# A change to a kernel

A Trainium2 kernel in Tile for eight cores. Each change is traced through the code before it is run; then its result is given, and at the end why.

## The inputs

From the reference program:

~~~python
kernel_name = 'mk_xattn_seq_d1_seqx_r2_ba63a2'
~~~

The reference program's inputs, by name, type and shape, before any split over the cores:

~~~text
x: bfloat16 [16, 512, 512]
ctx_1024: bfloat16 [16, 77, 512]
mask_BxS_ff1: bfloat16 [16, 512]
L0_xattn_Wq: bfloat16 [512, 512]
L0_xattn_bq: bfloat16 [512]
L0_xattn_Wk: bfloat16 [512, 512]
L0_xattn_bk: bfloat16 [512]
L0_xattn_Wv: bfloat16 [512, 512]
L0_xattn_bv: bfloat16 [512]
L0_xattn_Wg: bfloat16 [1024, 512]
L0_xattn_bg: bfloat16 [512]
~~~

## The kernel

This version passes the check below.

~~~python
import concourse.bass as bass
from concourse import libnrt, mybir
from concourse.libnrt import PhysicalAddress, get_dma_mask_from_physical
from concourse.masks import make_identity
BF = mybir.dt.bfloat16
F32 = mybir.dt.float32
ALU = mybir.AluOpType
AF = mybir.ActivationFunctionType
AX = mybir.AxisListType
ET = mybir.EngineType
CORES = 8
ARMS = 128
B = 2
D = 512
KC = 4
L = 77
ORDER = """
QB WT0 eQB eWT0 WT1 WT2 eWT1 eWT2 WT3 CT eWT3 eCT M1a M1b BI eM1a K0 eBI eM1b T00 eK0 T01 eT00.ACT K1 eT01.DVE
KW0 eK1 T10 eKW0 T11 eT10.DVE V0 eT11.ACT S0 eV0 X0 S1 E0 AC0 X1 eAC0 N0 VG0 E1 W0 N1 KW1 eVG0 eW0 GB0 A0 eKW1
G0 MK H0 W1 A1 th0 eW1 G1 y0 H1 o0 V1 th1 A2 G2 y1 o1 H2 eV1 A3 th2 G3 y2 H3 o2 T20 th3 T21 VG1 eT20.DVE
eT21.ACT y3 o3 S2 eVG1 AC1 X2 T30 eAC1 GB1 eT30.DVE E2 T31 eT31.DVE N2 S3 W2 X3 eW2 E3 A4 G4 N3 H4 A5 th4 G5
y4 H5 o4 W3 th5 eW3 y5 A6 G6 o5 H6 A7 th6 G7 y6 H7 o6 th7 y7 o7
"""
SL = 64
WARM = 5
J = 4
SCALE = 1.0 / float(D) ** 0.5
def input_shard_spec():
    every = ("core_a", "core_b", "hbm")
    return {
        "x": (every, None, None),
        "ctx_1024": (every, None, None),
        "mask_BxS_ff1": (every, None),
    }
def _phys_of_logical():
    return {libnrt.physical_to_logical_core_id(k, 0): k for k in range(ARMS)}
def kernel(tc, ins, outs):
    nc = tc.nc
    x, ctx, mask = ins["x"], ins["ctx_1024"], ins["mask_BxS_ff1"]
    wq, wk, wv, wg = (ins["L0_xattn_W" + n] for n in "qkvg")
    bq, bk, bv, bg = (ins["L0_xattn_b" + n] for n in "qkvg")
    out = outs[0]
    with (
        tc.tile_pool(name="sb", bufs=1) as sb,
        tc.tile_pool(name="wk", bufs=3) as wkp,
        tc.tile_pool(name="ps_t", bufs=2, space=bass.MemoryType.PSUM) as ps_t,
        tc.tile_pool(name="ps_m", bufs=2, space=bass.MemoryType.PSUM) as ps_m,
        tc.tile_pool(name="ps_g", bufs=2, space=bass.MemoryType.PSUM) as ps_g,
        tc.tile_pool(name="ps_a", bufs=2, space=bass.MemoryType.PSUM) as ps_a,
        tc.manual_schedule(engines={ET.PE, ET.DVE, ET.Activation, ET.SP}),
    ):
        m1 = sb.tile([128, CORES, 5 * SL], BF, name="m1")
        big = sb.tile([128, CORES, B * J * D], BF, name="big")
        ctx_s = sb.tile([L, B, D], BF, name="ctx_s")
        wk_s = sb.tile([128, KC, D], BF, name="wk_s")
        wq_s = sb.tile([128, KC, D], BF, name="wq_s")
        wv_s = sb.tile([128, KC, D], BF, name="wv_s")
        wg1_s = sb.tile([128, KC, SL], BF, name="wg1_s")
        wg2_s = sb.tile([128, KC, D], BF, name="wg2_s")
        x_s = sb.tile([128, B, J, D], BF, name="x_s")
        bq_row = sb.tile([KC, 128], BF, name="bq_row")
        brow = sb.tile([2 * KC, 128], BF, name="brow")
        bg_s = sb.tile([128, SL], BF, name="bg_s")
        msk = sb.tile([128, B, J], BF, name="msk")
        mskf = sb.tile([128, B, J], F32, name="mskf")
        ident = sb.tile([128, 128], BF, name="ident")
        zero = sb.tile([128, D], BF, name="zero")
        act0 = sb.tile([128, 1], F32, name="act0")
        mean = sb.tile([128, 128], BF, name="mean")
        nc.vector.memset(zero[:], 0.0)
        nc.vector.memset(mean[:], 1.0 / 128)
        make_identity(nc, ident[:])
        rows = lambda w: w.rearrange("(k p) d -> p k d", p=128)
        xr = x.rearrange("b (p j) d -> p b j d", j=J)
        wgr = rows(wg)
        wqr = rows(wq)
        by_chunk = lambda b_: b_.rearrange("(c p) -> c p", p=128)
        nc.sync.dma_start(out=wq_s[:, :, :256], in_=wqr[:, :, :256])
        nc.sync.dma_start(out=bq_row[:], in_=by_chunk(bq))
        nc.sync.dma_start(out=wq_s[:, :, 256:], in_=wqr[:, :, 256:])
        nc.sync.dma_start(out=ctx_s[:], in_=ctx.rearrange("b k d -> k b d"))
        nc.sync.dma_start(out=wk_s[:], in_=rows(wk))
        nc.sync.dma_start(out=x_s[:, 0], in_=xr[:, 0])
        nc.sync.dma_start(out=wv_s[:], in_=rows(wv))
        nc.sync.dma_start(out=wg2_s[:], in_=wgr[:, KC:])
        late = [
            nc.sync.dma_start(out=x_s[:, 1], in_=xr[:, 1]),
            nc.sync.dma_start(out=msk[:], in_=mask.rearrange("b (p j) -> p b j", j=J)),
        ]
        pid = nc.scalar.partition_id()
        nc.scalar.dma_start(out=wg1_s[:], in_=wgr[:, :KC, bass.ds(pid * SL, SL)])
        nc.scalar.dma_start(out=bg_s[:], in_=bg[bass.ds(pid * SL, SL)].unsqueeze(0).to_broadcast([128, SL]))
        nc.scalar.dma_start(out=brow[:KC, :], in_=by_chunk(bk))
        nc.scalar.dma_start(out=brow[KC:, :], in_=by_chunk(bv))
        nc.scalar.activation(act0[:], zero[:, :1], AF.Exp)
        for _ in range(WARM):
            pw = ps_a.tile([128, D], F32, tag="a")
            nc.tensor.matmul(pw[:], lhsT=zero[:, :128], rhs=zero[:], start=True, stop=True)
        wqT = sb.tile([128, KC, D], BF, name="wqT")
        pay = sb.tile([128, 5 * SL], BF, name="pay")
        ctxT = sb.tile([128, KC, B * L], BF, name="ctxT")
        bcol = sb.tile([128, 2 * KC], F32, name="bcol")
        bqb = sb.tile([128, KC, 128], BF, name="bqb")
        kpT = [sb.tile([128, KC, L], BF, name=f"kpT{b}") for b in range(B)]
        vpT = [sb.tile([128, KC, L], BF, name=f"vpT{b}") for b in range(B)]
        ks = [sb.tile([128, 5, L], BF, name=f"ks{b}") for b in range(B)]
        vh = [sb.tile([L, D], BF, name=f"vh{b}") for b in range(B)]
        vga = [sb.tile([L, D], BF, name=f"vga{b}") for b in range(B)]
        vg = [sb.tile([L, D], BF, name=f"vg{b}") for b in range(B)]
        xT = [sb.tile([128, KC, 256], BF, name=f"xT{p}") for p in range(4)]
        wT = [sb.tile([L, 2, 128], BF, name=f"wT{p}") for p in range(4)]
        mx, ex, sm, soft, ths, ys = {}, {}, {}, {}, {}, {}
        pt = {}
        step = {}
        def define(f):
            step[f.__name__] = f
        def copy(eng, out, in_):
            (nc.scalar.copy if eng == "ACT" else nc.vector.tensor_copy)(out, in_)
        @define
        def WT(ec):
            p = pt["WT", ec] = ps_t.tile([128, KC, 128], BF, tag="t", name=f"WT{ec}")
            for cc in range(KC):
                nc.tensor.transpose(p[:, cc, :], wq_s[:, cc, ec * 128 : (ec + 1) * 128], ident[:])
        @define
        def eWT(ec):
            nc.vector.tensor_copy(wqT[:, ec, :], pt["WT", ec][:].rearrange("p k c -> p (k c)"))
        @define
        def QB():
            p = pt["QB"] = ps_t.tile([128, KC], BF, tag="t", name="QB")
            nc.tensor.transpose(p[:], bq_row[:], ident[:KC, :KC])
        @define
        def eQB():
            nc.vector.tensor_copy(bqb[:], pt["QB"][:].unsqueeze(2).to_broadcast([128, KC, 128]))
        @define
        def BI():
            p = pt["BI"] = ps_t.tile([128, 2 * KC], BF, tag="t", name="BI")
            nc.tensor.transpose(p[:], brow[:], ident[: 2 * KC, : 2 * KC])
        @define
        def eBI():
            nc.vector.tensor_scalar(bcol[:, :KC], pt["BI"][:, :KC], SCALE, None, op0=ALU.mult)
            nc.vector.tensor_copy(bcol[:, KC:], pt["BI"][:, KC:])
        @define
        def CT():
            p = pt["CT"] = ps_t.tile([128, KC, B, L + 1], BF, tag="t", name="CT")
            for kc in range(KC):
                for b in range(B):
                    nc.tensor.transpose(p[:, kc, b, :L], ctx_s[:, b, kc * 128 : (kc + 1) * 128], ident[:L, :L])
        @define
        def eCT():
            nc.vector.tensor_copy(ctxT[:].rearrange("p k (b l) -> p k b l", b=B), pt["CT"][:, :, :, :L])
        @define
        def M1a():
            p = pt["M1"] = ps_m.tile([128, 5, SL], F32, tag="m", name="M1")
            for cc in range(KC):
                for ec in range(KC):
                    nc.tensor.matmul(
                        p[:, cc, :], lhsT=wqT[:, ec, cc * 128 : (cc + 1) * 128], rhs=wg1_s[:, ec, :],
                        start=ec == 0, stop=ec == KC - 1,
                    )
        @define
        def M1b():
            for ec in range(KC):
                nc.tensor.matmul(
                    pt["M1"][:, KC, :], lhsT=bqb[:, ec, :], rhs=wg1_s[:, ec, :], start=ec == 0, stop=ec == KC - 1
                )
        @define
        def eM1a():
            nc.scalar.copy(pay[:, : KC * SL], pt["M1"][:, :KC, :].rearrange("p k c -> p (k c)"))
        @define
        def eM1b():
            made = nc.vector.tensor_tensor(pay[:, KC * SL :], pt["M1"][:, KC, :], bg_s[:], op=ALU.add)
            for load in late:
                tc.add_manual_dep(
                    load.ins, made.ins.name,
                    mybir.DependencyInfo(mybir.DependencyClass.Sync, mybir.DependencyReason.DATA),
                    reason="the exchange goes first",
                )
            cc.remote_dma_broadcast_einops(m1[:], pay[:], remote_sem=cc.sems[-1], repeat="R p f -> S p R f")
            cc.wait_inc(cc.sems[-1], 16, acquire=[m1[:]])
        def along_keys(w, b, name):
            p = pt[name, b] = ps_m.tile([128, KC, L], F32, tag="m", name=f"{name}{b}")
            for dc in range(KC):
                for kc in range(KC):
                    nc.tensor.matmul(
                        p[:, dc, :], lhsT=w[:, kc, dc * 128 : (dc + 1) * 128], rhs=ctxT[:, kc, b * L : (b + 1) * L],
                        start=kc == 0, stop=kc == KC - 1,
                    )
        @define
        def K(b):
            along_keys(wk_s, b, "K")
        @define
        def eK(b):
            nc.vector.scalar_tensor_tensor(
                kpT[b][:], pt["K", b][:], SCALE, bcol[:, :KC].unsqueeze(2).to_broadcast([128, KC, L]),
                op0=ALU.mult, op1=ALU.add,
            )
        @define
        def KW(b):
            p = pt["KW", b] = ps_m.tile([128, 5, L], F32, tag="m", name=f"KW{b}")
            for cc_ in range(5):
                for ec in range(KC):
                    lhsT = wqT[:, ec, cc_ * 128 : (cc_ + 1) * 128] if cc_ < KC else bqb[:, ec, :]
                    nc.tensor.matmul(
                        p[:, cc_, :], lhsT=lhsT, rhs=kpT[b][:, ec, :], start=ec == 0, stop=ec == KC - 1
                    )
        @define
        def eKW(b):
            nc.scalar.copy(ks[b][:], pt["KW", b][:])
        @define
        def T(p, h):
            b, j = divmod(2 * p + h, J)
            q = pt["T", p, h] = ps_t.tile([128, KC, 128], BF, tag="t", name=f"T{p}{h}")
            for kc in range(KC):
                nc.tensor.transpose(q[:, kc, :], x_s[:, b, j, kc * 128 : (kc + 1) * 128], ident[:])
        @define
        def eT(p, h, eng):
            copy(eng, xT[p][:, :, h * 128 : (h + 1) * 128], pt["T", p, h][:])
        @define
        def S(p):
            sc = pt["S", p] = ps_m.tile([128, 2, L], F32, tag="m", name=f"S{p}")
            for h in range(2):
                for kc in range(KC):
                    nc.tensor.matmul(
                        sc[:, h, :], lhsT=xT[p][:, kc, h * 128 : (h + 1) * 128], rhs=ks[p // 2][:, kc, :],
                        start=kc == 0, stop=False,
                    )
                nc.tensor.matmul(sc[:, h, :], lhsT=mean[:], rhs=ks[p // 2][:, KC, :], start=False, stop=True)
        @define
        def X(p):
            mx[p] = sb.tile([128, 2], F32, name=f"mx{p}")
            nc.vector.reduce_max(mx[p][:], pt["S", p][:], axis=AX.X, negate=True)
        @define
        def E(p):
            ex[p] = sb.tile([128, 2, L], F32, name=f"e{p}")
            sm[p] = sb.tile([128, 2], F32, name=f"sm{p}")
            for h in range(2):
                nc.scalar.activation(
                    ex[p][:, h, :], pt["S", p][:, h, :], AF.Exp, bias=mx[p][:, h : h + 1],
                    accum_out=sm[p][:, h : h + 1],
                )
        @define
        def N(p):
            nc.vector.reciprocal(sm[p][:], sm[p][:])
            soft[p] = sb.tile([128, 2, L], BF, name=f"w{p}")
            nc.vector.tensor_tensor(
                soft[p][:], ex[p][:], sm[p][:].unsqueeze(2).to_broadcast([128, 2, L]), op=ALU.mult
            )
        @define
        def W(p):
            q = pt["W", p] = ps_t.tile([L, 2, 128], BF, tag="t", name=f"W{p}")
            for h in range(2):
                nc.tensor.transpose(q[:, h, :], soft[p][:, h, :], ident[:])
        @define
        def eW(p):
            nc.vector.tensor_copy(wT[p][:], pt["W", p][:])
        @define
        def V(b):
            along_keys(wv_s, b, "V")
        @define
        def eV(b):
            nc.vector.tensor_tensor(
                vpT[b][:], pt["V", b][:], bcol[:, KC:].unsqueeze(2).to_broadcast([128, KC, L]), op=ALU.add
            )
        @define
        def AC(b):
            q = pt["AC", b] = ps_t.tile([L, KC, 128], BF, tag="t", name=f"AC{b}")
            for kc in range(KC):
                nc.tensor.transpose(q[:, kc, :], vpT[b][:, kc, :], ident[:])
        @define
        def eAC(b):
            nc.scalar.mul(vh[b][:], pt["AC", b][:].rearrange("l k c -> l (k c)"), 0.5)
        @define
        def VG(b):
            q = pt["VG", b] = ps_m.tile([L, D], F32, tag="m", name=f"VG{b}")
            for kc in range(KC):
                nc.tensor.matmul(q[:], lhsT=vpT[b][:, kc, :], rhs=wg2_s[:, kc, :], start=kc == 0, stop=kc == KC - 1)
        @define
        def eVG(b):
            nc.scalar.copy(vga[b][:], pt["VG", b][:])
        @define
        def GB(b):
            nc.vector.tensor_tensor(
                vg[b][:].rearrange("l (r c) -> l r c", c=SL), vga[b][:].rearrange("l (r c) -> l r c", c=SL),
                m1[:L, :, KC * SL :], op=ALU.add,
            )
        @define
        def MK():
            nc.vector.tensor_copy(mskf[:], msk[:])
        @define
        def A(t):
            p, h = divmod(t, 2)
            q = pt["A", t] = ps_a.tile([128, D], F32, tag="a", name=f"A{t}")
            nc.tensor.matmul(q[:], lhsT=wT[p][:, h, :], rhs=vh[t // J][:], start=True, stop=True)
        @define
        def G(t):
            p, h = divmod(t, 2)
            q = pt["G", t] = ps_g.tile([128, D], F32, tag="g", name=f"G{t}")
            for kc in range(KC):
                nc.tensor.matmul(
                    q[:].rearrange("p (r c) -> p r c", c=SL), lhsT=xT[p][:, kc, h * 128 : (h + 1) * 128],
                    rhs=m1[:, :, kc * SL : (kc + 1) * SL], start=kc == 0, stop=False,
                )
        @define
        def H(t):
            p, h = divmod(t, 2)
            nc.tensor.matmul(pt["G", t][:], lhsT=wT[p][:, h, :], rhs=vg[t // J][:], start=False, stop=True)
        @define
        def th(t):
            ths[t] = wkp.tile([128, D], BF, tag="th", name=f"th{t}")
            nc.scalar.activation(ths[t][:], pt["G", t][:], AF.Tanh, scale=0.5)
        @define
        def y(t):
            ys[t] = wkp.tile([128, D], BF, tag="y", name=f"y{t}")
            nc.vector.scalar_tensor_tensor(ys[t][:], ths[t][:], 1.0, pt["A", t][:], op0=ALU.add, op1=ALU.mult)
        @define
        def o(t):
            b, j = divmod(t, J)
            nc.vector.scalar_tensor_tensor(
                pieces[t][:], ys[t][:], mskf[:, b, j : j + 1], x_s[:, b, j, :], op0=ALU.mult, op1=ALU.add
            )
        pieces = [sb.tile([128, D], BF, name=f"o{t}") for t in range(8)]
        NP = len(pieces)
        with tc.collective(
            replica_groups=[list(range(CORES))], shared_outs=[m1[:], big[:]], sems=1 + (CORES - 1) * NP
        ) as cc:
            for name in ORDER.split():
                name, *eng = name.split(".")
                what = name if name in step else name.rstrip("0123456789")
                step[what](*map(int, name[len(what) :]), *eng)
            first = [t * D for t in range(NP)]
            dst = out.rearrange("(r b) (p j) d -> r p b j d", b=B, j=J)
            dst_p = out.rearrange("(r b) (p j) d -> p r b j d", b=B, j=J)
            phys = _phys_of_logical()
            order = ((1,), (4, 5), (2, 3), (6, 7))
            sem = lambda r, k: cc.sems[(r - 1) * NP + k]
            for arm in tc.SwitchCoreId([ET.Pool, ET.SP], n=ARMS):
                me = int(arm) % ARMS
                rank = arm.logical % CORES
                base = arm.logical - rank
                root = phys[base]
                if rank:
                    pa = PhysicalAddress.from_phys(root)
                    for k, pc in enumerate(pieces):
                        cc.remote_dma(
                            big[:, rank, first[k] : first[k] + D], pc[:],
                            remote_sem=sem(rank, k), pid=pa.pnc, routing_id=pa.rid,
                            dma_engine_mask=get_dma_mask_from_physical(me, root),
                        )
                else:
                    cc.wait_entry_barrier(synchronizes=[big[:]])
                    for k in range(NP):
                        b, j = divmod(k, J)
                        nc.sync.dma_start(out=dst[0][:, b, j, :], in_=pieces[k][:])
                        for rs in order:
                            for r in rs:
                                mask_r = get_dma_mask_from_physical(phys[base + r], root)
                                cc.wait_inc(
                                    sem(r, k), mask_r.bit_count(), acquire=[big[:, r, first[k] : first[k] + D]]
                                )
                            nc.sync.dma_start(
                                out=dst_p[:, rs[0] : rs[-1] + 1, b, j, :],
                                in_=big[:, rs[0] : rs[-1] + 1, first[k] : first[k] + D],
                            )
~~~

## The check

Each version is built for the chip and then run in the instruction-level simulator with its race detector on. The run must end, and the outputs must be finite and agree with the reference within bounds. A version can fail by a data race, a semaphore race, a deadlock, NaN or inf, wrong values, a read of memory that it has not written, or a refusal by the build. The simulator fills memory that was never written with NaN and refuses most reads of bytes that still belong to an earlier tile. Tile gives a tile its slot at its first write; tiles of one tag take their slots in the order in which the code first writes them, while other ready work may be reordered; a deadlock over slots is found when the kernel is built.

## Change 1, to the kernel above

~~~diff
--- before.py
+++ after.py
@@ -15,14 +15,13 @@
 KC = 4
 L = 77
 ORDER = """
-QB WT0 eQB eWT0 WT1 WT2 eWT1 eWT2 WT3 CT eWT3 eCT M1a M1b BI eM1a K0 eBI eM1b T00 eK0 T01 eT00.ACT K1 eT01.DVE
-KW0 eK1 T10 eKW0 T11 eT10.DVE V0 eT11.ACT S0 eV0 X0 S1 E0 AC0 X1 eAC0 N0 VG0 E1 W0 N1 KW1 eVG0 eW0 GB0 A0 eKW1
-G0 MK H0 W1 A1 th0 eW1 G1 y0 H1 o0 V1 th1 A2 G2 y1 o1 H2 eV1 A3 th2 G3 y2 H3 o2 T20 th3 T21 VG1 eT20.DVE
-eT21.ACT y3 o3 S2 eVG1 AC1 X2 T30 eAC1 GB1 eT30.DVE E2 T31 eT31.DVE N2 S3 W2 X3 eW2 E3 A4 G4 N3 H4 A5 th4 G5
-y4 H5 o4 W3 th5 eW3 y5 A6 G6 o5 H6 A7 th6 G7 y6 H7 o6 th7 y7 o7
+Z9 Z6 QB BI eQB eBI Z4 CT0 eCT0 Z9 Z2 WT0 WT1 K0 eWT0 eWT1 WT3 WT2 eWT3 eWT2 T01 eK0 M1a eT01.ACT M1b KW0 eM1a
+eM1b T00 eKW0 V0 eT00.DVE S0 eV0 X0 AC0 VG0 E0 eAC0 N0 G0 MK eVG0 W0 eW0 T10 A0 eT10.DVE A1 H0 T11 th0 CT1 G1
+eT11.DVE eCT1 y0 T30 S1 eT30.DVE G2 X1 o0 E1 K1 N1 H1 eK1 W1 th1 T21 eW1 KW1 eT21.ACT y1 A2 o1 eKW1 H2 T20 th2
+V1 eT20.DVE S2 eV1 y2 VG1 X2 o2 E2 AC1 eVG1 G3 eAC1 N2 H3 W2 A3 th3 eW2 A4 y3 G4 o3 H4 A5 th4 T31 G5 eT31.ACT
+y4 o4 H5 S3 th5 G6 X3 y5 E3 G7 N3 o5 W3 eW3 H6 A6 th6 A7 H7 y6 th7 o6 y7 o7
 """
 SL = 64
-WARM = 5
 J = 4
 SCALE = 1.0 / float(D) ** 0.5
 def input_shard_spec():
@@ -75,27 +74,26 @@
         wgr = rows(wg)
         wqr = rows(wq)
         by_chunk = lambda b_: b_.rearrange("(c p) -> c p", p=128)
+        nc.sync.dma_start(out=ctx_s[:, 0], in_=ctx[0])
+        nc.sync.dma_start(out=wk_s[:], in_=rows(wk))
         nc.sync.dma_start(out=wq_s[:, :, :256], in_=wqr[:, :, :256])
-        nc.sync.dma_start(out=bq_row[:], in_=by_chunk(bq))
         nc.sync.dma_start(out=wq_s[:, :, 256:], in_=wqr[:, :, 256:])
-        nc.sync.dma_start(out=ctx_s[:], in_=ctx.rearrange("b k d -> k b d"))
-        nc.sync.dma_start(out=wk_s[:], in_=rows(wk))
-        nc.sync.dma_start(out=x_s[:, 0], in_=xr[:, 0])
+        nc.sync.dma_start(out=x_s[:, 0, :2], in_=xr[:, 0, :2])
         nc.sync.dma_start(out=wv_s[:], in_=rows(wv))
         nc.sync.dma_start(out=wg2_s[:], in_=wgr[:, KC:])
         late = [
+            nc.sync.dma_start(out=msk[:], in_=mask.rearrange("b (p j) -> p b j", j=J)),
+            nc.sync.dma_start(out=x_s[:, 0, 2:], in_=xr[:, 0, 2:]),
+            nc.sync.dma_start(out=ctx_s[:, 1], in_=ctx[1]),
             nc.sync.dma_start(out=x_s[:, 1], in_=xr[:, 1]),
-            nc.sync.dma_start(out=msk[:], in_=mask.rearrange("b (p j) -> p b j", j=J)),
         ]
+        nc.scalar.dma_start(out=brow[:KC, :], in_=by_chunk(bk))
+        nc.scalar.dma_start(out=bq_row[:], in_=by_chunk(bq))
+        nc.scalar.dma_start(out=brow[KC:, :], in_=by_chunk(bv))
         pid = nc.scalar.partition_id()
         nc.scalar.dma_start(out=wg1_s[:], in_=wgr[:, :KC, bass.ds(pid * SL, SL)])
         nc.scalar.dma_start(out=bg_s[:], in_=bg[bass.ds(pid * SL, SL)].unsqueeze(0).to_broadcast([128, SL]))
-        nc.scalar.dma_start(out=brow[:KC, :], in_=by_chunk(bk))
-        nc.scalar.dma_start(out=brow[KC:, :], in_=by_chunk(bv))
         nc.scalar.activation(act0[:], zero[:, :1], AF.Exp)
-        for _ in range(WARM):
-            pw = ps_a.tile([128, D], F32, tag="a")
-            nc.tensor.matmul(pw[:], lhsT=zero[:, :128], rhs=zero[:], start=True, stop=True)
         wqT = sb.tile([128, KC, D], BF, name="wqT")
         pay = sb.tile([128, 5 * SL], BF, name="pay")
         ctxT = sb.tile([128, KC, B * L], BF, name="ctxT")
@@ -105,7 +103,6 @@
         vpT = [sb.tile([128, KC, L], BF, name=f"vpT{b}") for b in range(B)]
         ks = [sb.tile([128, 5, L], BF, name=f"ks{b}") for b in range(B)]
         vh = [sb.tile([L, D], BF, name=f"vh{b}") for b in range(B)]
-        vga = [sb.tile([L, D], BF, name=f"vga{b}") for b in range(B)]
         vg = [sb.tile([L, D], BF, name=f"vg{b}") for b in range(B)]
         xT = [sb.tile([128, KC, 256], BF, name=f"xT{p}") for p in range(4)]
         wT = [sb.tile([L, 2, 128], BF, name=f"wT{p}") for p in range(4)]
@@ -140,14 +137,18 @@
             nc.vector.tensor_scalar(bcol[:, :KC], pt["BI"][:, :KC], SCALE, None, op0=ALU.mult)
             nc.vector.tensor_copy(bcol[:, KC:], pt["BI"][:, KC:])
         @define
-        def CT():
-            p = pt["CT"] = ps_t.tile([128, KC, B, L + 1], BF, tag="t", name="CT")
-            for kc in range(KC):
-                for b in range(B):
-                    nc.tensor.transpose(p[:, kc, b, :L], ctx_s[:, b, kc * 128 : (kc + 1) * 128], ident[:L, :L])
-        @define
-        def eCT():
-            nc.vector.tensor_copy(ctxT[:].rearrange("p k (b l) -> p k b l", b=B), pt["CT"][:, :, :, :L])
+        def CT(b):
+            p = pt["CT", b] = ps_t.tile([128, KC, L + 1], BF, tag="t", name=f"CT{b}")
+            for kc in range(KC):
+                nc.tensor.transpose(p[:, kc, :L], ctx_s[:, b, kc * 128 : (kc + 1) * 128], ident[:L, :L])
+        @define
+        def eCT(b):
+            nc.vector.tensor_copy(ctxT[:, :, b * L : (b + 1) * L], pt["CT", b][:, :, :L])
+        @define
+        def Z(n):
+            for _ in range(n):
+                q = ps_a.tile([128, D], F32, tag="a")
+                nc.tensor.matmul(q[:, :128], lhsT=zero[:, :128], rhs=zero[:, :128], start=True, stop=True)
         @define
         def M1a():
             p = pt["M1"] = ps_m.tile([128, 5, SL], F32, tag="m", name="M1")
@@ -276,11 +277,8 @@
                 nc.tensor.matmul(q[:], lhsT=vpT[b][:, kc, :], rhs=wg2_s[:, kc, :], start=kc == 0, stop=kc == KC - 1)
         @define
         def eVG(b):
-            nc.scalar.copy(vga[b][:], pt["VG", b][:])
-        @define
-        def GB(b):
             nc.vector.tensor_tensor(
-                vg[b][:].rearrange("l (r c) -> l r c", c=SL), vga[b][:].rearrange("l (r c) -> l r c", c=SL),
+                vg[b][:].rearrange("l (r c) -> l r c", c=SL), pt["VG", b][:].rearrange("l (r c) -> l r c", c=SL),
                 m1[:L, :, KC * SL :], op=ALU.add,
             )
         @define
~~~

### Trace

1. Hunks in order.
 - `ORDER` is rewritten: `Z` steps are added, `CT` becomes `CT0`/`CT1`, `GB` goes, and most steps move. It touches tags t, m, g, a (two PSUM slots each) and th, y (three each). `WARM` goes.
 - Loads: `ctx_s` splits by b, `x_s[:, 0]` splits into j 0-1 and 2-3, `late` grows from two loads to four, and `bq_row` and `brow` move to the front of the ACT queue. The `pw` loop goes.
 - `vga` goes.
 - `CT(b)`/`eCT(b)` use a `[128, KC, L + 1]` tile on tag t. `Z(n)` writes tag a.
 - `eVG` becomes a VectorE add from PSUM and `m1`, replacing the ScalarE copy and `GB`.

2. Name parsing. `Z9` is not in `step`, so `name.rstrip("0123456789")` gives `Z` with argument 9. `CT0` gives `CT`, 0, and `eT01.ACT` gives `eT`, 0, 1, ACT. `M1a`, `QB`, `BI`, `MK` resolve directly. No `GB` token remains, and `vga` has no reader left. In the list, `A`, `G`, `H`, `th`, `y`, `o` each appear for 0 to 7, `X`, `E`, `N`, `W`, `eW` for 0 to 3, and all eight `T`/`eT` pairs occur. Nothing is dropped.

3. Tag t slots, in first-write order: QB, BI, CT0, WT0, WT1, WT3, WT2, T01, T00, AC0, W0, T10, T11, CT1, T30, W1, T21, T20, AC1, W2, T31, W3. For each tile it is enough that the reader of the one two places back is listed earlier; "needs" below names that reader.
 - First: CT0 needs `eQB`, listed; WT0 needs `eBI`; WT1 needs `eCT0`, listed.
 - Middle: T11 needs `eW0`; CT1 needs `eT10`; T30 needs `eT11`; W1 needs `eCT1`; T21 needs `eT30`; T20 needs `eW1`. All are listed before.
 - Last: T31 needs `eAC1`, W3 needs `eW2`. Both are earlier.

4. Tag m: K0, M1, KW0, V0, S0, VG0, S1, K1, KW1, V1, S2, VG1, S3. KW0 needs `eK0`, which precedes `M1a`. V0 needs `eM1a` and `eM1b`; the line reads `eM1b T00 eKW0 V0`. S0 needs `eKW0`; VG0 needs `eV0`; S1 needs `E0`; K1 needs `eVG0`; KW1 needs `E1`; V1 needs `eK1`; S2 needs `eKW1`; VG1 needs `eV1`; S3 needs `E2`. Every one is earlier.

5. Tags g and a.
 - G2 needs `th0`, G3 `th1`, G4 `th2`, G5 `th3`, G6 `th4`, G7 `th5`; the last is in `H5 S3 th5 G6 ... G7`. G1 and G2 are open together, but in separate banks, so neither start flag clears the other's bits.
 - `Z` makes 15, then 4, then 11 tiles, each written by PE and read by nobody, so reuse waits only on PE's own earlier matmul; the Trainium skill's page on PSUM says PE writes land in issue order. All 30 precede A0.
 - A2 needs `y0`, A3 `y1`, A4 `y2`, A5 `y3`, A6 `y4`, A7 `y5`; all are listed earlier.
 - th3 needs `y0` and y3 needs `o0`: satisfied.

6. Producer before consumer on the moved steps.
 - `K0` reads `ctxT[:, kc, 0:77]`, written by `eCT0`. `K1` and `V1` read columns 77 to 153, written by `eCT1`, which comes before both.
 - `eK0` reads `bcol`, from `eBI`. `KW0` reads `bqb`, all of `wqT` and `kpT[0]`: `eQB`, four `eWT` and `eK0` precede it. WT3 before WT2 changes only slot order.
 - S0 has `eT01`, `eT00`, `eKW0`. S1 has `eT10`, `eT11`. S2 has `eT21`, `eT20`, `eKW1`. S3 has `eT30`, `eT31`.
 - H0 has `eVG0` and `eW0`; A0 has `eAC0`. A4 has `eAC1` and `eW2`; H4 has `eVG1`. H6 has `eW3`. G7 has `eT31`. No read precedes its write.

7. Late loads. Does an instruction needed by `eM1b` wait on a late load? `msk`, `x_s[:, 0, 2:]`, `ctx_s[:, 1]` and `x_s[:, 1]` wait for `eM1b`. `eM1b` needs `M1b` (`bqb`, `wg1_s`), `bg_s` and PE's earlier work, including CT0, T01 and K0.
 CT0 reads `ctx_s[:, 0, ...]`, bytes 0-1023 of the partition; the late load writes 1024-2047. T01 has p=0, h=1, hence b=0, j=1: bytes 1024-2047 of `x_s`, inside the early load of 0-2047; the late pieces cover 2048-4095 and 4096-8191. Even as plain intervals they are disjoint. First users of late bytes are MK, T10 (j=2), CT1 and T30 (b=1), all listed after `eM1b`.

8. Does the SP queue or a shared DMA counter close that cycle? All seven early SP loads sit before `late` in the queue, and only output stores follow. `wg1_s`, `bg_s`, `brow`, `bq_row` go from ACT. With 11 SP and 5 ACT loads and 8 hardware DMA counters, a counter could be shared between `msk` and `bg_s` if handed out in trace order. Ticks are assigned by walking the scheduled order, however, and the manual dependency places the late loads after `eM1b`, hence after `bg_s`. The cycle does not form on that reading.

9. `CT(b)` layout. The skill's page on PSUM warns that a 2-byte transpose writes in pairs and an odd count zeroes the next half-word. A run has 77 elements; rows step 78 × 2 = 156 bytes, a multiple of 4. The zero lands in padding slot 77, which `pt["CT", b][:, :, :L]` never reads. The tile is 624 bytes, inside one bank. Shapes in `eCT` are [128, 4, 77] on both sides.

10. New `eVG`: VectorE, inputs `pt["VG", b]` (PSUM, fp32) and `m1[:L, :, KC * SL :]` (SBUF, bf16). The page's limit is one PSUM tensor input, and there is exactly one. Views are [77, 8, 64]; all start at partition 0; the output is bf16 in SBUF, so no narrow PSUM write occurs. The result is `vg = VG + m1` without the intermediate bf16 rounding, so accuracy does not fall.

11. `eVG0` now holds the DVE queue and VG0's slot until the exchange arrives. Could a peer depend on anything behind it? From the listed steps the broadcast needs only `pay`, made by `eM1a` and `eM1b`, both earlier on every core. Its `cc.wait_inc(cc.sems[-1], 16, acquire=[m1[:]])` is traced before `G0` and `eVG0`. No circular wait; the semaphore count is untouched.

12. Bank sharing across engines. M1 is written by `M1a` and `M1b`, then read by ACT and DVE. `M1b`'s start flag clears bits and not the data of finished groups. Same-tile accesses by two engines in one bank are serialized, which also covers X and E on `S`.

13. Load shapes: `ctx[0]` is [77, 512] into `ctx_s[:, 0]`; `xr[:, 0, :2]` is [128, 2, 512]. The union of pieces covers all of `ctx_s` and `x_s`. `o` reads `x_s[:, b, j, :]` and `mskf` after these loads and MK. SBUF shrinks by `vga`.

14. Weighing. No fault was established. The riskiest new access is T01's read of `x_s` ahead of `M1a` while later pieces of that tile are held back for `eM1b`; `nc.sync.dma_start(out=x_s[:, 0, :2], in_=xr[:, 0, :2])` closes it, since j=1 is in that piece. Remaining doubt is the DMA counter assignment of step 8. The forecast is a pass.

Verdict before the run: it passes the check (chance of passing: 86 in 100).

### Result

The version passed the check.

## Why change 1 passed

A near version read memory that it had not written, or went out of bounds:

~~~text
concourse.bass_interp.WorkerFailure: Worker process crashed during simulation: 1 (exit code 1), 2 (exit code 1), 3 (exit code 1), 4 (exit code 1), 5 (exit code 1), 6 (exit code 1), 7 (exit code 1), 8 (exit code 1)
Worker 1 raised RuntimeError: Attempt to read data for sbuf tensor wT1_177 (id: 44) accessed memory that's uninitialized
(The other workers' errors are in this exception's `raised`, and on stderr.)
~~~

From that version to this one:

~~~diff
--- before.py
+++ after.py
@@ -16,9 +16,9 @@
 L = 77
 ORDER = """
-Z9 Z6 QB BI eBI eQB Z5 CT0 eCT0 Z9 Z1 WT0 WT1 K0 eWT0 eWT1 WT3 WT2 eWT3 eWT2 T00 eK0 M1a eT00.ACT M1b KW0 eM1a
-eM1b T01 eKW0 V0 eT01.DVE S0 eV0 X0 AC0 VG0 E0 eAC0 N0 G0 MK eVG0 W0 eW0 T11 H0 eT11.DVE A0 th0 T10 G1
-eT10.DVE y0 T31 o0 T20 S1 eT20.ACT eT31.DVE A1 X1 H1 CT1 E1 G2 eCT1 th1 N1 V1 y1 H2 o1 K1 th2 W1 G3 eK1 eW1
-eV1 A2 H3 y2 KW1 th3 o2 A3 eKW1 T21 y3 AC1 eT21.ACT VG1 o3 eAC1 S2 eVG1 G4 X2 E2 G5 N2 H5 W2 H4 eW2 T30 th4 A4
-eT30.DVE A5 th5 y4 S3 G6 o4 X3 y5 G7 E3 o5 H7 N3 H6 th6 W3 eW3 th7 A7 A6 y6 o6 y7 o7
+Z9 Z6 QB BI eQB eBI Z4 CT0 eCT0 Z9 Z2 WT0 WT1 K0 eWT0 eWT1 WT3 WT2 eWT3 eWT2 T01 eK0 M1a eT01.ACT M1b KW0 eM1a
+eM1b T00 eKW0 V0 eT00.DVE S0 eV0 X0 AC0 VG0 E0 eAC0 N0 G0 MK eVG0 W0 eW0 T10 A0 eT10.DVE A1 H0 T11 th0 CT1 G1
+eT11.DVE eCT1 y0 T30 S1 eT30.DVE G2 X1 o0 E1 K1 N1 H1 eK1 W1 th1 T21 eW1 KW1 eT21.ACT y1 A2 o1 eKW1 H2 T20 th2
+V1 eT20.DVE S2 eV1 y2 VG1 X2 o2 E2 AC1 eVG1 G3 eAC1 N2 H3 W2 A3 th3 eW2 A4 y3 G4 o3 H4 A5 th4 T31 G5 eT31.ACT
+y4 o4 H5 S3 th5 G6 X3 y5 E3 G7 N3 o5 W3 eW3 H6 A6 th6 A7 H7 y6 th7 o6 y7 o7
 """
 SL = 64
~~~

The change rewrites `ORDER`, and that is where it could most easily have broken. `tc.manual_schedule` covers PE and DVE, and the steps are traced in list order, so a step listed ahead of its producer has no earlier write to depend on. `wT[p]` is written only by `eW(p)`; `A(t)` and `H(t)` read it at `p, h = divmod(t, 2)`. In this version `eW1` comes before `A2` and `H2` (`th1 T21 eW1 KW1 eT21.ACT y1 A2 o1 eKW1 H2`). `eW2` comes before `A4` and `H4`, and `eW3` before `H6`.

The near version had `y1 H2 o1 K1 th2 W1 G3 eK1 eW1`. `H2` has p=1, so it reads `wT[1]` before `eW1` has written it. That fits the message, "sbuf tensor wT1_177 ... accessed memory that's uninitialized". The message does not name the reader, but the list leaves only `H2`: the other readers of that tile, `A2`, `H3` and `A3`, all stand after `eW1`. The same list put `H5` and `H4` before `eW2`, and `H7` and `H6` before `eW3`; no message shows those. The deciding rule comes from the check's statement and the message: a matmul's read of never-written bytes is refused.

On a chip. No chip run of this version is shown, and a pass in the simulator leaves that open.

The trace in hindsight. The forecast was right. Step 6, producer before consumer, decided it. The tag t and m sequences, the 15, 4 and 11 `Z` tiles, the 624-byte `CT` tile and the 7, 4 and 5 loads recount correctly. Step 6 never lists `eW1` before `A2`, `A3`, `H2` and `H3`, the pairing the near version broke; only "No read precedes its write" covers it. Step 14 named T01's read of `x_s` instead as the riskiest. Step 8 rested on a reading of how DMA counters are assigned; the pass shows that no such deadlock arose in this build, not which assignment was made.

To carry over. When a hand-written step order is changed, list for every consumer of each tile (here both `A(t)` and `H(t)` for `wT[t // 2]`) the step that writes it, and confirm that step stands earlier for every index.
